# A change to a kernel

A Trainium2 kernel in raw Bass. Each change is traced through the code before it is run; then its result is given, and at the end why.

## The kernel

This version passes the check below. Parts that the changes do not touch are left out, as marked.

~~~python
from contextlib import ExitStack
import concourse.bass as bass
from concourse import mybir
F32 = mybir.dt.float32
F32R = mybir.dt.float32r
BF16 = mybir.dt.bfloat16
ACT = mybir.ActivationFunctionType
ALU = mybir.AluOpType
AX = mybir.AxisListType.X
P = 128
NB, L, D = 8, 512, 256
KD = D // P
# ... lines 13 to 16 left out
NH, DH = 16, 16
GH = 4
NG = NH // GH
KT = L // P
NT = NB * KT
SLOTS = 3
QROWS = SLOTS * DH
MPARTS = 2
SROWS = QROWS + MPARTS
HALF = P // 2
STORES = 2
LEAD = 7
BLK = 32
# ... lines 30 to 45 left out
def build(nc, x, xT, condT, cond_w, vec, up_wT, down_wT, gen_w, gen_base, gen_bias,
          wqT, wkT, wvT, woT, gate_wT, hid_wT, out_wT, outT):
    ctx = ExitStack()
    with ctx:
# ... lines 50 to 53 left out
        def pb(c, name, shape, dt=F32):
            names[0] += 1
            return c.enter_context(nc.psum_tensor(f"{name}_{names[0]}", shape, dt))
# ... lines 57 to 68 left out
        shared = sb(ctx, "shared", [P, NB * KT * D])
# ... lines 70 to 75 left out
        qo_dram = nc.dram_tensor("q_parts", [NB, NH, QROWS, L], F32, kind="Internal").ap()
        ko_dram = nc.dram_tensor("k_parts", [NB, NH, QROWS, L], F32, kind="Internal").ap()
        gen_dram = nc.dram_tensor("generated", [2, NB, P, 256], F32, kind="Internal").ap()
        den_dram = nc.dram_tensor("denominators", [NB, NH, L], F32, kind="Internal").ap()
        rec_dram = nc.dram_tensor("reciprocals", [NB, NH, L], F32, kind="Internal").ap()
        max_dram = nc.dram_tensor("maxima", [NB, NG, MPARTS, BLK, P // BLK, BLK], F32, kind="Internal").ap()
        all_stages(nc, ExitStack(), sb, pb, sem, x, xT, condT, cond_w, vec, up_wT, down_wT,
# ... lines 83 to 85 left out
def all_stages(nc, ctx, sb, pb, sem, x, xT, condT, cond_w, vec, up_wT, down_wT,
# ... lines 87 to 89 left out
    with ctx:
# ... lines 91 to 95 left out
        ssq = sb(ctx, "ssq", [P, NT])
        rms = sb(ctx, "rms", [P, NT])
        r0 = sb(ctx, "r0", [P, NT])
# ... lines 99 to 107 left out
        mx = [sb(ctx, f"mx{i}", [P, BLK]) for i in range(2)]
        mT = sb(ctx, "mT", [P, BLK])
        dens = sb(ctx, "dens", [P, NH * L // P])
# ... lines 111 to 141 left out
        vtmp = at("vtmp", [P, KT, D])
# ... lines 143 to 156 left out
        xtok = shared[:].rearrange("p (b t d) -> p b t d", b=NB, t=KT)
# ... lines 158 to 172 left out
        qring = at("qring", [P, NG, GH // 2, L], F32R)
        kring = at("kring", [P, NG, GH // 2, L], F32R)
        pbuf = [shared[:].rearrange("p (a k t) -> p a k t", a=GH, k=KT),
                at("pbuf1", [P, GH, KT, L])[:]]
        RING = NG * GH // 2 * L * 4
# ... lines 178 to 190 left out
        region(EARLY + 2 * RING, GH * KT * L * 4)
        ffn_hi[1] = at("ffn_hi1", [P, KD, L], F32R)
        ffn_lo[1] = at("ffn_lo1", [P, KD, L], F32R)
        p_hi = [at(f"p_hi{i}", [P, L], F32R) for i in range(4)]
        p_lo = [at(f"p_lo{i}", [P, L], F32R) for i in range(4)]
        sum_hi = at("sum_hi", [P, L], F32R)
        sum_lo = at("sum_lo", [P, L], F32R)
        silu = [shared[:, n * L:(n + 1) * L] for n in range(2)]
        p_f = shared[:, 2 * L:3 * L]
        xsum = shared[:, 3 * L:4 * L]
        rstd = shared[:, 4 * L:5 * L]
        d = shared[:, 5 * L:7 * L].rearrange("p (k t) -> p k t", k=KD)
        fsq = shared[:, 7 * L:9 * L].rearrange("p (k t) -> p k t", k=KD)
        region(EARLY + 2 * RING + GH * KT * L * 4, EARLY + LATE - (EARLY + 2 * RING + GH * KT * L * 4))
        vaug = at("vaug", [P, KT, NH, DH + 1])
        oaug = [at(f"oaug{i}", [P, L]) for i in range(2)]
        opk = at("opk", [P, KD, L])
        with ExitStack() as banks:
            gate_ps = pb(banks, "gate_ps", [P, FF])
            val_ps = pb(banks, "val_ps", [P, FF])
            qT_ps = pb(banks, "qT_ps", [P, KF, P], BF16)
# ... lines 212 to 222 stand in the diff
            "up0_loaded up1_loaded up2_loaded up3_loaded down_loaded norm_loaded small_loaded cond_zeroed cond_loaded xT0_loaded xT1_loaded x0_loaded xT_loaded x_loaded "
            "chunk0_loaded chunk1_loaded base_loaded consts up_hi up_lo down_abs wsum wq_chain down_q "
            "cond_ps cv cvx c3 sq_chain ssq r0sq r0 xs_f xs_hi xs gate_done gelu val_done h qchain q "
            "qT_ps qT down x1 x1T_ps x1T gen_zeroed gen_ps gen gen0_stored gen1_stored gen_loaded gend basev").split()}
        S = {n: sem(ctx, "b_" + n) for n in (
            "wv av_zeroed minus vaug_ones raw_hi raw_lo setup "
            "x1_hi x1_lo g_hi g_lo l1d_ps dn_f dn_hi dn_lo l1u_ps x2 sqa addA suma_ps lna rn "
            "t h h_hi h_lo qk_ps qk_hi qk_lo qk0_out qk1_out v_ps vtmp vaug "
            "mx_zeroed mx_ready mx_free mT m_hi m_lo max_out "
            "st_ready exp av_step oaug oden0_out oden1_out opk0_in opk1_in dens_in lnd rcp rec_out den_in on on_hi on_lo op_ps x3 "
            "sqf addF sumf_ps lnf rf").split()}
        ring = [sem(ctx, f"b_ring{g}_loaded") for g in range(NG)]
        mrow = [sem(ctx, f"b_mrow{g}_loaded") for g in range(NG)]
        F = {n: sem(ctx, "c_" + n) for n in (
            "w_hi w_lo t h gate_done silu hid_done pf p_hi p_lo out_step "
            "xb x4 added sum_hi sum_lo stat d sq ln rstd e fin stored").split()}
        block = ctx.enter_context(nc.Block())
        def up_cols(n):
            c = (n + 2) % 4 * 512
            return slice(c, c + 512)
# ... lines 243 to 246 left out
        def opening(step):
            order = [(j, i) for j in (-1, 0) for i in range(NH)]
# ... lines 249 to 254 left out
        def behind(j):
            return 2 if isinstance(j, int) and j == NB else 0
        def iterations(eng):
            for j in (1, 2):
                yield flags(j)
            with eng.Fori(3, NB - 1) as j:
                yield (j, True, True, True, True)
            for j in (NB - 1, NB):
                yield flags(j)
        def wait(eng, name, count):
            if not (isinstance(count, int) and count <= 0):
                eng.wait_ge(S[name], count)
        def wait_apart(eng, name, count, held):
            if isinstance(count, int):
                return wait(eng, name, count)
            value = eng.to_reg(count)
            eng.wait_ge(*held)
            eng.wait_ge(S[name], value)
        def one(ap, i):
            return ap[:, bass.ds(i, 1)]
        def x_of(b, k):
# ... lines 276 to 288 stand in the diff
                eng.wait_ge(S[f"opk{par}_in"], 128 * (f + 1))
            engine.tensor_tensor(opk[:], opk[:], hf[:], ALU.mult).then_inc(S["on"], 1)
        def low_heads(engine, eng, f):
            wait(eng, "on_hi", f + 1)
            engine.tensor_tensor(m_lo[:], opk[:], m_hi[:].bitcast(F32), ALU.subtract).then_inc(S["on_lo"], 1)
        ALL_SCORES = KT * NH * NB
        ALL_STEPS = 4 * NG * NB
        def batches(eng):
            yield 0, 0, True, False
            yield 1, 1, True, True
            with eng.Fori(1, NB // 2 - 1) as pair:
                for par in range(2):
                    yield 2 * pair + par, par, True, True
            yield NB - 2, 0, True, True
            yield NB - 1, 1, True, True
        stat = (av_ps, misc)
        halves = [(hh, slice(hh * L // 2, (hh + 1) * L // 2)) for hh in range(2)]
        def both(ap):
            return ap.unsqueeze(1).broadcast_to([P, KD, ap.shape[1]])
        def wait_ffn(eng, name, count):
            if not (isinstance(count, int) and count <= 0):
# ... lines 310 to 321 left out
        def _(sp):
# ... lines 323 to 340 left out
            for cc in range(2, NCHUNK):
                sp.wait_ge(A["gen_ps"], ROUNDS * (cc - 1))
                sp.dma_start(chunk[cc % 2][:], gen_w[cc]).then_inc(A[f"chunk{cc % 2}_loaded"], 16)
                if cc == 4:
                    sp.wait_ge(A["x1"], 2 * KT)
# ... lines 346 to 351 left out
            def load_ring(b, g):
                if isinstance(b, int) and b == 0:
                    sp.wait_ge(A["val_done"], NT)
                else:
                    wait_apart(sp, "st_ready", 2 * (NH * (b - 1) + GH * (g + 1)), (S["raw_lo"], 3))
                for par in range(2):
                    sp.wait_ge(S[f"qk{par}_out"], 16 * 2 * STORES * (b + 1))
                for dram, dst in ((qo_dram, qring), (ko_dram, kring)):
                    heads = dram[bass.ds(b, 1), g * GH:(g + 1) * GH, :, :].rearrange(
                        "a (c s) r q -> s (a r) c q", s=2)
                    for s in range(2):
                        sp.dma_start(dst[s * HALF:s * HALF + QROWS, g].bitcast(F32), heads[s]).then_inc(ring[g], 16)
            def store_max(b, g):
                wait(sp, "m_lo", NG * b + g + 1)
# ... lines 366 to 368 left out
            def load_max(b, g):
                wait(sp, "max_out", 16 * MPARTS * (NG * b + g + 1))
                rows = max_dram[bass.ds(b, 1), g].rearrange("a m (s r) n q -> (a m) s (r n q)", r=GH // 2 * KT)
                for s in range(2):
                    row = s * HALF + QROWS
                    sp.dma_start(qring[row:row + MPARTS, g].rearrange("m c q -> m (c q)").bitcast(F32), rows[:, s]) \
# ... lines 375 to 384 left out
            def store_heads(b, g):
                wait(sp, "oaug", NG * b + g + 1)
                if g == 0:
                    wait(sp, "on_lo", b)
                sp.dma_start(den_dram[bass.ds(b, 1), GH * g:GH * (g + 1), :].rearrange("a h q -> (a h) q"),
                             oaug[g % 2][DH:DH + 97:32, :]).then_inc(S[f"oden{g % 2}_out"], 16)
                for a in range(GH):
                    h = GH * g + a
                    sp.dma_start(opk[(h % 8) * DH:(h % 8 + 1) * DH, h // 8, :], oaug[g % 2][32 * a:32 * a + DH, :]) \
                        .then_inc(S[f"opk{g % 2}_in"], 16)
            def spread_sums(f, p):
                if p is not None:
# ... lines 397 to 403 left out
            def compact(dram, f):
                return dram[bass.ds(f, 1)].rearrange("a h (r c) -> (a h r) c", c=NH * L // P)
            def gather_sums(f):
                for half in range(2):
                    wait_apart(sp, f"oden{half}_out", 16 * NG // 2 * (f + 1), (S["raw_lo"], 3))
# ... lines 409 to 413 left out
            def key_units():
                sp.wait_ge(S["minus"], 1)
                for s in range(2):
                    for part in range(MPARTS):
                        row = s * HALF + QROWS + part
                        sp.dma_start(kring[row:row + 1].bitcast(F32), dens[0:HALF, :]).then_inc(S["setup"], 16)
            def step(j, has_a, has_p, has_b, has_f, i):
                b, p, f = j - 1, j, j - 2
                if i == 0 and has_b:
# ... lines 423 to 425 left out
                if i in (1, 5, 9) and has_b:
                    store_max(b, (i + 3) // 4)
                if i in (2, 6, 10) and has_b:
                    load_max(b, (i + 2) // 4)
                if 2 <= i < 6 and has_p:
# ... lines 431 to 437 left out
                if i == 7 and has_p:
                    load_ring(p, 0)
                    if isinstance(j, int) and j == 0:
                        key_units()
                if i == 7 and has_f:
                    spread_sums(f, p if has_p else None)
                if i == 7 and has_p:
                    load_ring(p, 1)
                if i == 10 and has_b:
                    store_heads(b, 0)
                if i == 11 and has_p:
                    load_ring(p, 2)
                if i == 11 and has_b:
                    store_heads(b, 1)
                if i == 13 and has_p:
                    store_max(p, 0)
                if i == 14 and has_p:
# ... lines 455 to 464 left out
            opening(step)(0, NH - 1)
            for turn in iterations(sp):
                for i in range(NH):
                    step(*turn, i)
                    if i in (2, 7, 10) and isinstance(turn[0], int) and turn[0] == NB:
                        load_ffn_weights((2, 7, 10).index(i))
            for i in range(NH):
# ... lines 472 to 483 left out
        def _(pool):
# ... lines 485 to 496 left out
            for m in mx:
# ... lines 498 to 500 left out
            def split_max(G, b, g):
                wait_apart(pool, "max_out", 16 * MPARTS * G, (S["mx_zeroed"], 2))
                wait_apart(pool, "mT", G + 1, (S["mx_zeroed"], 2))
                nc.gpsimd.tensor_copy(mparts[:, 0], mT[:]).then_inc(S["m_hi"], 1)
                wait_apart(pool, "m_hi", G + 1, (S["mx_zeroed"], 2))
                sub(mparts[:, 1], mT[:], mparts[:, 0].bitcast(F32)).then_inc(S["m_lo"], 1)
            def step(j, has_a, has_p, has_b, has_f, i):
                a, p, b, f = j + 1, j, j - 1, j - 2
                if i == 0 and has_p:
# ... lines 510 to 512 left out
                if isinstance(j, int) and j == 1 and i == 0:
                    pool.wait_ge(S["vaug_ones"], 1)
                if i < KT and has_b:
                    wait(pool, "vtmp", 2 * b + i // 2 + 1)
                    wait_apart(pool, "av_step", 4 * (NG * b - 1) + i + 1, (S["mx_zeroed"], 2))
                    nc.gpsimd.tensor_copy(vaug[:, i, :, 0:DH], vtmp[:, i].rearrange("p (h d) -> p h d", d=DH)) \
                        .then_inc(S["vaug"], 1)
                if i == 1 and has_a:
                    wait(pool, "g_hi", a + 1)
                    sub(g_lo[:], one(gen, a).rearrange("p a n -> p (a n)"), g_hi[:].bitcast(F32)) \
                        .then_inc(S["g_lo"], 1)
                if i == 5 and has_a:
                    wait(pool, "x1_hi", a + 1)
                    sub(m_lo[:], x_all(a), m_hi[:].bitcast(F32)).then_inc(S["x1_lo"], 1)
                if i == 8 and has_a:
                    wait(pool, "dn_hi", a + 1)
                    sub(dn_lo, tmp[:], dn_hi.bitcast(F32)).then_inc(S["dn_lo"], 1)
                if i == 9 and has_f:
                    normalise_heads(nc.gpsimd, pool, f)
                if i == 10 and has_f:
                    low_heads(nc.gpsimd, pool, f)
                if i == 12 and has_a:
                    wait(pool, "sqa", a + 1)
                    nc.gpsimd.tensor_tensor(tmp[:], hf[:, 0], hf[:, 1], ALU.add).then_inc(S["addA"], 1)
                if i == 14 and has_f:
                    wait(pool, "sqf", f + 1)
# ... lines 539 to 547 stand in the diff
                        wait_apart(pool, "addF", f + 1, (S["mx_zeroed"], 2))
                    for k in range(KD):
                        nc.gpsimd.tensor_tensor(hf[:, k], x_of(a, k), rn[:], ALU.mult).then_inc(S["t"], 1)
            for n, w in enumerate("qko"):
                wait(pool, "raw_hi", n + 1)
                sub(w_lo[w][:].rearrange("p k n -> p (k n)"), shared[:, n * 512:(n + 1) * 512],
                    w_hi[w][:].rearrange("p k n -> p (k n)").bitcast(F32)).then_inc(S["raw_lo"], 1)
            opening(step)(0, NH - 1)
            pool.wait_ge(A["down"], NT)
            nc.gpsimd.memset(vaug[:], 1.0).then_inc(S["vaug_ones"], 1)
            for turn in iterations(pool):
                for i in range(NH):
                    step(*turn, i)
            for i in range(NH):
                step(*ending, i)
        @block.scalar
        def _(act):
            act.dma_start(condw[:, 0], cond_w[0]).then_inc(A["norm_loaded"], 16)
            act.wait_ge(A["cond_zeroed"], 1)
            act.dma_start(cond_diag[0:C, 0, :], condT).then_inc(A["cond_loaded"], 16)
            act.dma_start(cond_diag[C:2 * C, 1, :], condT).then_inc(A["cond_loaded"], 16)
# ... lines 569 to 577 left out
            def squares(n0, n1):
                for n in range(n0, n1):
                    if n:
                        act.wait_ge(A["sq_chain"], n)
                    nc.scalar.activation(sq[:], xtok[:, n // KT, n % KT], ACT.Square,
# ... lines 583 to 597 left out
            squares(0, KT)
            roots(0, KT)
# ... lines 600 to 608 left out
            def evac_qT(n):
                act.wait_ge(A["qT_ps"], n + 1)
                if not (isinstance(n, int) and n == 0):
# ... lines 612 to 618 left out
            def store_round(cc, r):
                act.wait_ge(A["gen_ps"], ROUNDS * cc + r + 1)
                if not (isinstance(cc, int) and cc == 0):
# ... lines 622 to 630 left out
                act.wait_ge(wload, 64)
                for w in names:
                    n = "qko".index(w)
                    nc.scalar.activation(w_hi[w][:].rearrange("p k n -> p (k n)"), raw[:, n * 512:(n + 1) * 512],
                                         ACT.Copy).then_inc(S["raw_hi"], 1)
            def copy(out, in_):
                return nc.scalar.activation(out, in_, ACT.Copy)
            def evac_heads(b, g):
                wait(act, "av_step", 4 * (NG * b + g + 1))
                wait(act, f"opk{g % 2}_in", 64 * (2 * b + g // 2))
                wait(act, f"oden{g % 2}_out", 16 * (2 * b + g // 2))
                copy(oaug[g % 2][:], av_ps[:]).then_inc(S["oaug"], 1)
            def log_mean(out, ps, ready, count, name):
                wait(act, ready, count)
                nc.scalar.activation(out, ps, ACT.Ln, bias=eps6[:]).then_inc(S[name], 1)
            def root(out, count, ln_name, name):
                wait_apart(act, ln_name, count, (S["raw_hi"], 3))
                nc.scalar.activation(out, out, ACT.Exp, scale=-0.5).then_inc(S[name], 1)
            def inverse_root(f):
                log_mean(one(gen, f).rearrange("p a n -> p (a n)"), misc[:], "sumf_ps", f + 1, "lnf")
# ... lines 651 to 662 stand in the diff
                    if m == 0:
                        wait(act, "l1u_ps", KD * (p + 1))
                    wait(act, f"qk{m % 2}_out", 16 * STORES * (2 * p + m // 2))
                    copy(stage[m % 2][:, 0], misc[:]).then_inc(S["qk_hi"], 1)
                if i == 5 and has_a:
                    wait(act, "qk_ps", 4 * a)
                    copy(m_hi[:], x_all(a)).then_inc(S["x1_hi"], 1)
                if i in (6, 7) and has_p:
                    u = i - 6
                    wait(act, "v_ps", 2 * p + u + 1)
                    wait(act, "vaug", KT * p)
                    copy(vtmp[:, 2 * u:2 * u + 2].rearrange("p t n -> p (t n)"), misc[:]).then_inc(S["vtmp"], 1)
                if i == 8 and has_a:
                    wait(act, "l1d_ps", a + 1)
                    nc.scalar.activation(tmp[:], misc[:], ACT.Relu, bias=vecs[:, V_BD, 0:1]) \
                        .then_inc(S["dn_f"], 1)
                    wait(act, "dn_f", a + 1)
                    if has_p:
                        wait(act, "qk0_out", 16 * STORES * 2 * (p + 1))
                    copy(dn_hi, tmp[:]).then_inc(S["dn_hi"], 1)
                if i == 10 + behind(j) and has_f:
                    wait(act, "on", f + 1)
                    copy(m_hi[:], opk[:]).then_inc(S["on_hi"], 1)
                if i == 14 and isinstance(j, int) and j < 1:
                    nc.scalar.preload_act_table_set("natural_log_exp_and_others")
                if i == 14 and has_a:
                    log_mean(rn[:], misc[:], "suma_ps", a + 1, "lna")
                if i == 15 and has_f and not behind(j):
                    inverse_root(f)
                if has_b:
                    h = NH * b + i
                    g = i // GH
                    if i % GH == 0:
                        wait(act, "av_step", 4 * (NG * b + g - 1))
                    if isinstance(b, int) and b == 0 and i == 0:
                        wait(act, "raw_lo", 3)
                    for half in range(2):
# ... lines 700 to 705 stand in the diff
                    wait_apart(act, "lnd", f + 1, (S["raw_hi"], 3))
                    nc.scalar.activation(dens[:], dens[:], ACT.Exp, scale=-1.0).then_inc(S["rcp"], 1)
                if i == 0 and has_p:
                    for k in range(KD):
                        wait(act, "h", KD * p + k + 1)
                        copy(m_hi[:, k], hf[:, k]).then_inc(S["h_hi"], 1)
                if i == 1 and has_a:
                    act.wait_ge(A["gend"], a + 1 if isinstance(a, int) else NB)
                    wait(act, "l1u_ps", 2 * a)
                    copy(g_hi[:], one(gen, a).rearrange("p a n -> p (a n)")).then_inc(S["g_hi"], 1)
                if i == 14 and has_a:
                    root(rn[:], a + 1, "lna", "rn")
                if i == 11 and has_a:
                    if has_f:
                        wait(act, "on", f + 1)
                    wait_apart(act, "x2", KD * (a + 1), (S["raw_hi"], 3))
                    nc.scalar.activation(hf[:], x_all(a), ACT.Square).then_inc(S["sqa"], 1)
                if i == 13 + behind(j) and has_f:
                    wait(act, "x3", KD * (f + 1))
                    if has_a:
# ... lines 726 to 729 left out
                if i in (7, 11, 15) and has_b:
                    evac_heads(b, i // 4 - 1)
            upto = opening(step)
            for i in range(NB // 2):
                first, last = i == 0, i == NB // 2 - 1
                for c in range(2):
                    for t in range(KT):
# ... lines 737 to 742 left out
                        if not first or u >= 3:
                            evac_x1T(n - 3, (2 * i + (u - 3) // KT) if u >= 3 else 2 * i - 1, (t - 3) % KT)
# ... lines 745 to 757 left out
                        if first and u == 2:
                            act.wait_ge(A["x_loaded"], 16 * (NB - 1))
                            squares(KT, 4 * KT)
                        if first and u == 3:
                            squares(4 * KT, NT)
                            roots(KT, NT)
# ... lines 764 to 771 left out
            evac_qT(NT - 2)
            evac_x1T(NT - 3, NB - 1, 1)
            upto(0, 6)
            evac_qT(NT - 1)
            evac_x1T(NT - 2, NB - 1, 2)
            upto(0, 8)
            evac_x1T(NT - 1, NB - 1, 3)
            upto(0, NH - 1)
            for turn in iterations(act):
                for i in range(NH):
                    step(*turn, i)
            for b, par, makes, ends in batches(act):
                for f in range(KF):
                    n = KF * b + f
                    if makes:
                        wait_ffn(act, "gate_done", n + 1)
                        wait_ffn(act, "pf", n - 1)
                        nc.scalar.activation(silu[f % 2], fgate_ps[f % 2], ACT.Silu).then_inc(F["silu"], 1)
                    if isinstance(b, int) and (b, f) in ACT_LAST:
                        if ACT_LAST[b, f] in (5, 15):
                            nc.scalar.preload_act_table_set("natural_log_exp_and_others")
# ... lines 793 to 799 left out
                        wait_ffn(act, "d", b)
                        nc.scalar.activation(fsq, d, ACT.Square).then_inc(F["sq"], 1)
                    if makes:
                        wait_ffn(act, "pf", n + 1)
                        wait_ffn(act, "out_step", n - 3)
                        nc.scalar.activation(p_hi[f % 4][:], p_f, ACT.Copy).then_inc(F["p_hi"], 1)
                    if f == 2 and makes:
                        for k in range(KD):
                            wait_ffn(act, "t", KD * b + k + 1)
                            nc.scalar.activation(x_of(b, k), x_of(b, k), ACT.Identity,
                                                 bias=afob[:, k, bass.ds(b, 1)]).then_inc(F["xb"], 1)
                    if f == 5 and ends:
                        if not (isinstance(b, int) and b == 1):
                            nc.scalar.preload_act_table_set("natural_log_exp_and_others")
                        wait_ffn(act, "stat", 2 * b)
                        nc.scalar.activation(rstd, av_ps[:], ACT.Ln, bias=eps5[:]).then_inc(F["ln"], 1)
                        wait_ffn(act, "ln", b)
                        nc.scalar.activation(rstd, rstd, ACT.Exp, scale=-0.5).then_inc(F["rstd"], 1)
                    if f == 7 and ends:
                        wait_ffn(act, "e", b)
# ... lines 820 to 829 stand in the diff
                wait_ffn(act, "ln", NB + hh)
                nc.scalar.activation(rstd[:, cs], rstd[:, cs], ACT.Exp, scale=-0.5).then_inc(F["rstd"], 1)
            for hh, cs in halves:
                wait_ffn(act, "e", NB + hh)
                for k in range(KD):
                    nc.scalar.activation(xres[:, NB - 1, k, cs], d[:, k, cs], ACT.Identity, scale=w2[:, k:k + 1],
                                         bias=c3[:, k, NB - 1:NB]).then_inc(F["fin"], 1)
        @block.vector
        def _(dve):
            def scaled_x(b):
                if isinstance(b, int):
                    if b < 2:
                        dve.wait_ge(A[f"xT{b}_loaded"], 16)
                    else:
                        dve.wait_ge(A["xT_loaded"], 16 * (NB - 2))
                if not (isinstance(b, int) and b == 0):
                    dve.wait_ge(A["xs_hi"], b)
                    dve.wait_ge(A["xs"], b)
                for k in range(KD):
                    ins = nc.vector.tensor_scalar(
# ... lines 850 to 852 left out
            def low_x(b, par):
                dve.wait_ge(A["xs_hi"], b + 1)
                if not (isinstance(b, int) and b < 2):
# ... lines 856 to 863 left out
            for n in range(4):
# ... lines 865 to 869 left out
                if n == 1:
                    dve.wait_ge(A["r0sq"], 1)
                    nc.vector.reciprocal(r0[:, 0:KT], rms[:, 0:KT]).then_inc(A["r0"], 1)
            dve.wait_ge(A["down_loaded"], 16)
            nc.vector.tensor_reduce(wabs[:], down_raw, AX, ALU.add, apply_absolute_value=True) \
# ... lines 875 to 902 left out
                for k in range(KD):
                    dve.wait_ge(A["c3"], 2 + k)
                    nc.vector.tensor_scalar(c3[:, k], c3[:, k], vecs[:, V_B, k:k + 1], None, ALU.add)
            def residual(n, b, t):
                dve.wait_ge(A["down"], n + 1)
                if not (isinstance(n, int) and n == 0):
                    dve.wait_ge(A["x1T_ps"], n)
                nc.vector.scalar_tensor_tensor(
                    out=x1[:], in0=y_ps[:, 0:D], scalar=deq[:, t:t + 1],
                    in1=xtok[:, bass.ds(b, 1), t].rearrange("p a d -> p (a d)"),
                    op0=ALU.mult, op1=ALU.add).then_inc(A["x1"], 1)
            def generated(b):
                if b == 0:
                    dve.wait_ge(A["gen_loaded"], 32)
                nc.vector.scalar_tensor_tensor(out=gen[:, b], in0=gen[:, b], scalar=0.1, in1=base[:],
                                               op0=ALU.mult, op1=ALU.add).then_inc(A["gend"], 1)
            def turn_max(G, g):
                wait(dve, "mx_free", 16 * (G + 1))
                wait(dve, "m_lo", G)
                wait(dve, "mT", G)
# ... lines 923 to 938 stand in the diff
                    nc.vector.tensor_tensor(stage[m % 2][:, 1], misc[:], stage[m % 2][:, 0].bitcast(F32),
                                            ALU.subtract).then_inc(S["qk_lo"], 1)
                if i in (10, 11) and has_a:
                    k = i - 10
                    wait(dve, "l1u_ps", KD * a + k + 1)
                    nc.vector.scalar_tensor_tensor(out=x_of(a, k), in0=misc[:],
                                                   scalar=vecs[:, V_BU, k:k + 1], in1=x_of(a, k),
                                                   op0=ALU.add, op1=ALU.add).then_inc(S["x2"], 1)
                if i - behind(j) in (12, 13) and has_f:
                    k = i - behind(j) - 12
                    wait(dve, "op_ps", KD * f + k + 1)
# ... lines 950 to 959 stand in the diff
                first, last = i == 0, i == NB // 2 - 1
                for c in range(2):
                    for t in range(KT):
                        u = 4 * c + t
                        n = 8 * i + u
                        if not first or u >= 2:
                            m = u - 2
                            residual(n - 2, (2 * i + m // KT) if m >= 0 else 2 * i - 1, m % KT)
                        if n in DVE_PLAN:
                            upto(*DVE_PLAN[n])
                        dve.wait_ge(A["val_done"], n + 1)
                        dve.wait_ge(A["gelu"], n + 1)
                        dve.wait_ge(A["r0"], 1 if first and u < 4 else 2)
                        nc.vector.scalar_tensor_tensor(out=h[:], in0=val_ps[:], scalar=r0[:, bass.ds(n, 1)],
                                                       in1=gelu[:], op0=ALU.mult, op1=ALU.mult) \
                            .then_inc(A["h"], 1)
                        dve.wait_ge(A["h"], n + 1)
                        nc.vector.tensor_reduce(amax[:], h[:], AX, ALU.max, apply_absolute_value=True) \
                            .then_inc(A["qchain"], 1)
                        dve.wait_ge(A["qchain"], 5 * n + 1)
# ... lines 980 to 997 left out
                        if first and u == 3:
                            dve.wait_ge(A["r0sq"], 2)
                            nc.vector.reciprocal(r0[:, KT:NT], rms[:, KT:NT]).then_inc(A["r0"], 1)
# ... lines 1001 to 1006 left out
            residual(NT - 2, NB - 1, 2)
            upto(0, 9)
            residual(NT - 1, NB - 1, 3)
            upto(0, NH - 1)
            dve.wait_ge(A["x1T"], NT)
# ... lines 1012 to 1032 left out
            def split_weights(n):
                src, hi, lo = piece(*PIECES[n])
                if n < 4:
                    wait(dve, "st_ready", 2 * (NH * (NB - 1) + GH * 2))
                else:
                    wait(dve, "st_ready", 2 * NH * NB)
# ... lines 1039 to 1042 left out
            for turn in iterations(dve):
                for i in range(NH):
                    step(*turn, i)
                    if isinstance(turn[0], int) and turn[0] == NB:
                        if 9 <= i < 13:
                            split_weights(i - 9)
                        if i == 13:
                            wait(dve, "st_ready", 2 * (NH * (NB - 1) + GH * 3))
                            wait(dve, "vaug", KT * NB)
# ... lines 1052 to 1056 left out
            for b, par, makes, ends in batches(dve):
                for f in range(KF):
                    n = KF * b + f
                    if isinstance(b, int) and (b, f) in DVE_LAST:
# ... lines 1061 to 1097 left out
                    if f in (2, 4, 5) and not (isinstance(b, int) and b == NB - 1):
# ... lines 1099 to 1122 left out
        def _(pe):
# ... lines 1124 to 1143 left out
            def up(ps, col, par, t, split=None):
                for half in range(2):
                    if split is not None:
                        pe.wait_ge(A["up_lo"], split + half)
                    o = col + half * 512
# ... lines 1149 to 1155 left out
            def down(n):
                pe.wait_ge(A["qT"], n + 1)
                if not (isinstance(n, int) and n == 0):
# ... lines 1159 to 1162 left out
            def transpose_q(n):
                pe.wait_ge(A["q"], n + 1)
                if not (isinstance(n, int) and n == 0):
# ... lines 1166 to 1169 left out
            def transpose_x1(n):
                pe.wait_ge(A["x1"], n + 1)
                if not (isinstance(n, int) and n == 0):
# ... lines 1173 to 1176 left out
            def generate(cc, r, c):
                if r == 0:
                    pe.wait_ge(A[f"chunk{c}_loaded"], 16 * (cc // 2 + 1))
                if isinstance(cc, int) and cc == 0 and r == 0:
                    pe.wait_ge(A["wq_chain"], 1)
                else:
                    pe.wait_ge(A["gen"], ROUNDS * cc + r)
                for ct in range(4):
                    ins = nc.tensor.matmul(gen_ps[32 * ct:32 * ct + 2 * NB, :],
                                           cond_diag[:].rearrange("p a b -> p (a b)"), chunk[c][:, 4 * r + ct],
                                           start=True, stop=True)
                ins.then_inc(A["gen_ps"], 1)
            free = []
            def take_misc(name_after, count_after):
                for use in free:
                    wait(pe, *use)
                free[:] = [(name_after, count_after)]
            def product(out, stat, mov, ks):
                steps = [(k, s, m) for k in ks for s, m in hi_lo_passes(stat, mov)]
                for n, (k, s, m) in enumerate(steps):
                    ins = nc.tensor.matmul(out, s(k), m(k), start=n == 0, stop=n == len(steps) - 1)
                return ins
            def cut(t, c0, n):
                return lambda k: t[:, k, c0:c0 + n]
            moving = (cut(m_hi, 0, L), cut(m_lo, 0, L))
            def mean_square(f):
# ... lines 1203 to 1213 stand in the diff
                a, p, b, f = j + 1, j, j - 1, j - 2
                if i == 0 and not isinstance(j, int):
                    free[:] = [("lnf", j - 2)]
                elif i == 0 and j == NB - 1:
                    free[:] = [("lnf", j - 2)]
                if isinstance(j, int) and (j, i) == (-1, 7):
                    pe.wait_ge(A["gen"], ROUNDS * NCHUNK)
                if isinstance(j, int) and (j, i) == (0, 1):
                    wait(pe, "raw_lo", 3)
# ... lines 1223 to 1236 stand in the diff
                if has_b and i % GH == 0:
                    pe.wait_ge(mrow[i // GH], 32 * (b + 1))
                has_av = (has_b and i >= GH) or (has_f and i < GH)
                def weigh_values():
                    vb, vg = (b, i // GH - 1) if i >= GH else (f, NG - 1)
                    kt = i % GH
                    G = NG * vb + vg
                    if kt == 0:
                        wait(pe, "exp", 2 * GH * (G + 1))
                        wait(pe, "oaug", G)
                    if vg == 0:
                        wait(pe, "vaug", KT * vb + kt + 1)
                    for c in range(GH):
                        ins = nc.tensor.matmul(av_ps[32 * c:32 * c + DH + 1, :], vaug[:, kt, GH * vg + c, :],
                                               pbuf[vg % 2][:, c, kt, :], start=kt == 0, stop=kt == KT - 1)
                    ins.then_inc(S["av_step"], 1)
                for half in range(2):
                    if has_b:
                        wait(pe, "exp", 2 * (NH * b + i) + half - 1)
                    for kt in (2 * half, 2 * half + 1):
                        if has_b:
                            g, r = i // GH, i % 2 * HALF
# ... lines 1259 to 1266 stand in the diff
                        weigh_values()
                if 1 <= i < 5 and has_p:
                    m = i - 1
                    take_misc("qk_lo", 4 * p + m + 1)
                    n = "qk"[m // 2]
                    o = (m % 2) * P
                    wait(pe, "h_hi", KD * (p + 1))
                    for k in range(KD):
                        for w in (w_lo[n], w_hi[n]):
                            nc.tensor.matmul(misc[:], w[:, k, o:o + P], m_hi[:, k],
                                             start=k == 0 and w is w_lo[n], stop=False)
                    wait(pe, "h_lo", KD * (p + 1))
                    for k in range(KD):
                        ins = nc.tensor.matmul(misc[:], w_hi[n][:, k, o:o + P], m_lo[:, k],
                                               start=False, stop=k == KD - 1)
                    ins.then_inc(S["qk_ps"], 1)
                if i in (5, 6) and has_p:
                    take_misc("vtmp", 2 * p + i - 5 + 1)
                    for t in range(2):
                        kt = 2 * (i - 5) + t
                        for k in range(KD):
                            ins = nc.tensor.matmul(misc[:, t * D:(t + 1) * D], hf[:, k, kt * P:(kt + 1) * P],
# ... lines 1289 to 1317 left out
            for i in range(NB // 2):
                first = i == 0
                for c in range(2):
                    for t in range(KT):
# ... lines 1322 to 1350 left out
            down(NT - 2)
            upto(0, 6)
            transpose_q(NT - 1)
            transpose_x1(NT - 2)
            upto(0, 9)
            down(NT - 1)
            transpose_x1(NT - 1)
            upto(0, NH - 1)
            for turn in iterations(pe):
                for i in range(NH):
# ... lines 1361 to 1366 left out
            def gate(b, f, rows):
                n = KF * b + f
                if isinstance(b, int) and n == 0:
                    wait(pe, "mx_free", ALL_SCORES)
# ... lines 1371 to 1374 left out
                ffn_product(fgate_ps[f % 2], (lambda k: gate_hi[:, k, f * P:(f + 1) * P],
# ... lines 1376 to 1380 left out
            for i in range(GH):
                step(*ending, i)
            wait(pe, "exp", 2 * NH * NB)
            for b, par, makes, ends in batches(pe):
                rows = (lambda k: ffn_hi[par][:, k], lambda k: ffn_lo[par][:, k])
                for f in range(KF):
                    n = KF * b + f
                    if makes and not (isinstance(b, int) and n < 2):
                        gate(b, f, rows)
                    if isinstance(b, int) and (b, f) == (0, 2):
                        mean_square(NB - 2)
                    if isinstance(b, int) and (b, f) in PE_LAST:
# ... lines 1393 to 1399 left out
                    if makes and f >= 2 or ends and f < 2:
                        g = (f - 2) % KF
                        wait_ffn(pe, "p_lo", n - 1)
                        if isinstance(b, int) and b == 0 and g in (0, KF // 2):
# ... lines 1404 to 1412 left out
                    if f in (2, 5) and ends:
                        if isinstance(b, int) and b == 1:
                            wait(pe, "oaug", NG * NB)
# ... lines 1416 to 1470 left out
~~~

## The check

Each version is built for the chip and then run in the instruction-level simulator with its race detector on. The run must end, and the outputs must be finite and agree with the reference within bounds. A version can fail by a data race, a semaphore race, a deadlock, NaN or inf, wrong values, a read of memory that it has not written, or a refusal by the build. The simulator fills memory that was never written with NaN and refuses most reads of bytes that still belong to an earlier tile. The race detector takes semaphore waits and drains, with what follows from them, as order. Queue order serves between TensorE's matmuls and transposes, except in the row-tile case below; on another engine it does not order a compute instruction's write after an earlier compute instruction's read, whatever the distance. It also counts as data races, when nothing orders them, two engines on one PSUM bank and 32-partition quadrant, reads included; two matmuls from different row tiles of one tiling mode into one bank and quadrant; and two Pool instructions in which different Q7 cores both read or both write the same 16 partitions, the cores being counted from each operand's start partition. A wait on an engine's compute instruction covers its earlier compute instructions. Most reads of SBUF or PSUM bytes last written under another tensor's name are refused, padding included.

## Change 1, to the kernel above

~~~diff
--- before.py
+++ after.py
@@ -212,11 +212,12 @@
             y_ps = pb(banks, "y_ps", [P, D + D])
             x1T_ps = pb(banks, "x1T_ps", [P, KD, 2 * P])
             gen_ps = pb(banks, "gen_ps", [P, 512])
-        mx_ps = [pb(ctx, f"mx_ps{i}", [P, L]) for i in range(2)]
+        mx_ps = pb(ctx, "mx_ps", [P, 2, L])
         st_ps = [pb(ctx, f"st_ps{i}", [P, 2, L]) for i in range(2)]
         av_ps = pb(ctx, "av_ps", [P, L])
         misc = pb(ctx, "misc_ps", [P, L])
-        fgate_ps = [mx_ps[n][:] for n in range(2)]
+        fgate_ps = [mx_ps[:, n] for n in range(2)]
+        wide_ps = [mx_ps, st_ps[0]]
         fhid_ps = [st_ps[n][:, 0] for n in range(2)]
         fout_ps = [st_ps[n][:, 1] for n in range(2)]
         A = {n: sem(ctx, "a_" + n) for n in (
@@ -276,13 +277,18 @@
             return one(xres, b)[:, :, k].rearrange("p a t -> p (a t)")
         def x_all(b):
             return one(xres, b).rearrange("p a k t -> p (a k) t")
-        def head_of(j, i):
-            return (j - 1, i + LEAD) if i + LEAD < NH else (j, i + LEAD - NH)
-        def has_max(i, has_p, has_b):
-            return has_b if i + LEAD < NH else has_p
-        def split_group(i):
-            h = (i + LEAD) % NH
-            return h // GH if h % GH == GH - 1 else None
+        def heads_of(j, i, has_p, has_b):
+            if isinstance(j, int) and j == 0:
+                return [(0, i + LEAD - NH)] if 0 <= i + LEAD - NH < GH else []
+            if isinstance(j, int) and j == 1 and GH + 2 * i < LEAD + i + 1:
+                return [(0, GH + 2 * i), (0, GH + 2 * i + 1)]
+            if i + LEAD < NH:
+                return [(j - 1, i + LEAD)] if has_b else []
+            return [(j, i + LEAD - NH)] if has_p else []
+        def is_wide(j):
+            return isinstance(j, int) and j == 0
+        def groups_of(heads):
+            return [(mb, h // GH) for mb, h in heads if h % GH == GH - 1]
         def normalise_heads(engine, eng, f):
             wait(eng, "den_in", 32 * (f + 1))
             for par in range(2):
@@ -539,9 +545,8 @@
                     if has_a:
                         wait(pool, "suma_ps", a + 1)
                     nc.gpsimd.tensor_tensor(tmp[:], hf[:, 0], hf[:, 1], ALU.add).then_inc(S["addF"], 1)
-                if has_max(i, has_p, has_b) and split_group(i) is not None:
-                    mb, h = head_of(j, i)
-                    split_max(NG * mb + split_group(i), mb, split_group(i))
+                for mb, g in groups_of(heads_of(j, i, has_p, has_b)):
+                    split_max(NG * mb + g, mb, g)
                 if i == NH - 1 and has_a:
                     wait_apart(pool, "rn", a + 1, (S["mx_zeroed"], 2))
                     if has_f:
@@ -651,12 +656,15 @@
                 root(one(gen, f).rearrange("p a n -> p (a n)"), f + 1, "lnf", "rf")
             def step(j, has_a, has_p, has_b, has_f, i):
                 a, p, b, f = j + 1, j, j - 1, j - 2
-                if i == 0 and has_p:
+                def scale_rows():
                     for k in range(KD):
                         wait(act, "t", KD * p + k + 1)
                         nc.scalar.activation(hf[:, k], hf[:, k], ACT.Identity,
                                              scale=cv[:, C_GA, k, bass.ds(p, 1)],
                                              bias=cv[:, C_BA, k, bass.ds(p, 1)]).then_inc(S["h"], 1)
+                opens = isinstance(j, int) and j == 1
+                if i == 0 and has_p and not opens:
+                    scale_rows()
                 if 2 <= i < 6 and has_p:
                     m = i - 2
                     wait(act, "qk_ps", 4 * p + m + 1)
@@ -700,6 +708,8 @@
                         wait(act, "st_ready", 2 * h + half + 1)
                         nc.scalar.activation(pbuf[g % 2][:, i % GH, 2 * half:2 * half + 2], st_ps[half][:],
                                              ACT.Exp, scale=float(DH) ** -0.5).then_inc(S["exp"], 1)
+                if i == 0 and has_p and opens:
+                    scale_rows()
                 if i == 5 and has_f:
                     wait_apart(act, "dens_in", 16 * (f + 1), (S["raw_hi"], 3))
                     nc.scalar.activation(dens[:], dens[:], ACT.Ln).then_inc(S["lnd"], 1)
@@ -820,10 +830,10 @@
                         for k in range(KD):
                             nc.scalar.activation(x_of(b - 1, k), d[:, k], ACT.Identity, scale=w2[:, k:k + 1],
                                                  bias=c3[:, k, bass.ds(b - 1, 1)]).then_inc(F["fin"], 1)
+            nc.scalar.preload_act_table_set("natural_log_exp_and_others")
             for hh, cs in halves:
                 wait_ffn(act, "d", NB + hh)
                 nc.scalar.activation(fsq[:, :, cs], d[:, :, cs], ACT.Square).then_inc(F["sq"], 1)
-            nc.scalar.preload_act_table_set("natural_log_exp_and_others")
             for hh, cs in halves:
                 wait_ffn(act, "stat", 2 * NB + 1 + hh)
                 nc.scalar.activation(rstd[:, cs], stat[hh][:, cs], ACT.Ln, bias=eps5[:]).then_inc(F["ln"], 1)
@@ -923,16 +933,23 @@
                 nc.vector.transpose(mT[:], mx[g % 2][:]).then_inc(S["mT"], 1)
             def step(j, has_a, has_p, has_b, has_f, i):
                 a, p, b, f = j + 1, j, j - 1, j - 2
-                def take_maxima(tiles):
-                    if has_max(i, has_p, has_b):
-                        mb, h = head_of(j, i)
-                        for qt in tiles:
-                            wait(dve, "mx_ready", KT * (NH * mb + h) + qt + 1)
-                            col = (h % 2 * (GH // 2) + h % GH // 2) * KT + qt
-                            nc.vector.tensor_reduce(mx[h // GH % 2][:, col:col + 1], mx_ps[qt % 2][:], AX,
+                heads = heads_of(j, i, has_p, has_b)
+                maxima = [(mb, h, qt) for mb, h in heads for qt in range(KT)]
+                def take_maxima(some):
+                    for mb, h, qt in some:
+                        n = KT * (NH * mb + h) + qt
+                        col = (h % 2 * (GH // 2) + h % GH // 2) * KT + qt
+                        if is_wide(j):
+                            if qt % 2:
+                                wait(dve, "mx_ready", n + 1)
+                                nc.vector.tensor_reduce(mx[0][:, col - 1:col + 1], wide_ps[n // 2 % 2][:], AX,
+                                                        ALU.max).then_inc(S["mx_free"], 2)
+                        else:
+                            wait(dve, "mx_ready", n + 1)
+                            nc.vector.tensor_reduce(mx[h // GH % 2][:, col:col + 1], mx_ps[:, qt % 2], AX,
                                                     ALU.max).then_inc(S["mx_free"], 1)
-                early = 1 if i in (1, 2, 10) else 2
-                take_maxima(range(early))
+                early = 1 if i in (1, 2, 10) and not is_wide(j) else 2
+                take_maxima(maxima[:early])
                 if 2 <= i < 6 and has_p:
                     m = i - 2
                     wait(dve, "qk_hi", 4 * p + m + 1)
@@ -950,10 +967,9 @@
                     nc.vector.scalar_tensor_tensor(out=x_of(f, k), in0=misc[:],
                                                    scalar=cv[:, C_AA, k, bass.ds(f, 1)], in1=x_of(f, k),
                                                    op0=ALU.mult, op1=ALU.add).then_inc(S["x3"], 1)
-                take_maxima(range(early, KT))
-                if has_max(i, has_p, has_b) and split_group(i) is not None:
-                    mb, h = head_of(j, i)
-                    turn_max(NG * mb + split_group(i), split_group(i))
+                take_maxima(maxima[early:])
+                for mb, g in groups_of(heads):
+                    turn_max(NG * mb + g, g)
             upto = opening(step)
             dve.wait_ge(S["mx_zeroed"], 2)
             for i in range(NB // 2):
@@ -1203,11 +1219,16 @@
                 take_misc("lnf", f + 1)
                 wait(pe, "addF", f + 1)
                 nc.tensor.matmul(misc[:], mean_w[:], tmp[:], start=True, stop=True).then_inc(S["sumf_ps"], 1)
-            def max_scores(mb, h, qt):
+            def max_scores(mb, h, qt, wide):
                 n = KT * (NH * mb + h) + qt
-                wait(pe, "mx_free", n - 1)
                 r = h % 2 * HALF
-                nc.tensor.matmul(mx_ps[qt % 2][:], qring[r:r + QROWS, h // GH, h % GH // 2, qt * P:(qt + 1) * P],
+                if wide:
+                    wait(pe, "mx_free", n // 2 * 2 - 2)
+                    out = wide_ps[n // 2 % 2][:, qt % 2]
+                else:
+                    wait(pe, "mx_free", n - 1)
+                    out = mx_ps[:, qt % 2]
+                nc.tensor.matmul(out, qring[r:r + QROWS, h // GH, h % GH // 2, qt * P:(qt + 1) * P],
                                  kring[r:r + QROWS, h // GH, h % GH // 2, :], start=True, stop=True) \
                     .then_inc(S["mx_ready"], 1)
             def step(j, has_a, has_p, has_b, has_f, i):
@@ -1223,14 +1244,15 @@
                     pe.wait_ge(S["wv"], 1)
                 if isinstance(j, int) and (j, i) == (0, NH - LEAD):
                     pe.wait_ge(A["gelu"], NT)
+                    pe.wait_ge(A["h"], NT)
                 if isinstance(j, int) and (j, i) == (1, 0):
                     pe.wait_ge(S["setup"], 16 * 2 * MPARTS)
                     pe.wait_ge(S["av_zeroed"], 1)
-                    pe.wait_ge(A["h"], NT)
+                    wait(pe, "mx_free", KT * GH)
                     pe.wait_ge(A["qT"], NT)
                     pe.wait_ge(A["x1"], NT)
-                if has_max(i, has_p, has_b):
-                    mb, h = head_of(j, i)
+                heads = heads_of(j, i, has_p, has_b)
+                for mb, h in heads:
                     mg = h // GH
                     if h % GH == 0 or (isinstance(j, int) and j == 0 and i == NH - LEAD):
                         pe.wait_ge(ring[mg], 64 * (mb + 1))
@@ -1259,8 +1281,8 @@
                             ins = nc.tensor.matmul(st_ps[half][:, kt % 2],
                                                    kring[r:r + SROWS, g, i % GH // 2, kt * P:(kt + 1) * P],
                                                    qring[r:r + SROWS, g, i % GH // 2, :], start=True, stop=True)
-                        if has_max(i, has_p, has_b):
-                            max_scores(mb, h, kt)
+                        for m in range(kt * len(heads), (kt + 1) * len(heads)):
+                            max_scores(*heads[m // KT], m % KT, is_wide(j))
                     if has_b:
                         ins.then_inc(S["st_ready"], 1)
                     if half == 0 and has_av:
~~~

### Trace

1. The hunks in order.
 - PSUM: `mx_ps` becomes one tensor `[P, 2, L]`. `fgate_ps` slices it, and `wide_ps = [mx_ps, st_ps[0]]`.
 - Schedule helpers: `heads_of`, `is_wide` and `groups_of` replace `head_of`, `has_max` and `split_group`.
 - Pool: `split_max` loops over the finished groups.
 - ACT: `scale_rows()` moves behind the exps at j=1, i=0.
 - ACT tail: `preload_act_table_set` moves ahead of the Squares.
 - DVE: `take_maxima` works over a list, and the wide form takes two banks per reduce with `mx_free` +2. `turn_max` loops over groups.
 - PE: `max_scores` gains `wide`. The `A["h"]` wait moves to (0, 9), and a wait for `mx_free` 16 appears at (1, 0).
 - PE: the inner loop spreads `len(heads)` heads over kt.

2. PSUM space and shape. `[P, 2, L]` fp32 is 4 KiB per partition, two banks, the same as the two former tensors. With st_ps 4, av 1 and misc 1 the sum is 8 banks. Each matmul output `mx_ps[:, qt % 2]` or `wide_ps[..][:, qt % 2]` is 512 fp32, one bank. The wide reduce reads `[P, 2, L]` over X into two columns `col - 1:col + 1`, with one PSUM input. The shapes are legal.

3. Does wide use st_ps[0] before its earlier user is finished? By the order of the opening allocations its banks appear to be those of val_ps, which `h` on DVE reads. At (0, NH-LEAD) = (0, 9) PE now waits `A["gelu"]` NT and `A["h"]` NT before the first wide matmul. PE has already issued `transpose_q(NT - 1)`, which waits q NT, and q follows h in that trip. The moved wait therefore adds no cycle, and the reuse is closed by `pe.wait_ge(A["h"], NT)`.

4. Wide trips at j=0. `0 <= i + 7 - 16 < 4` gives i = 9..12, heads 0..3, one per step.
 - Head 0: n=0,1 write wide_ps[0], wait count -2, skipped. n=2,3 write wide_ps[1], count 0, skipped.
 - Head 1: n=4,5 wait `mx_free` 2, the reduce of n=0,1. n=6,7 wait 4.
 - Head 3: n=14,15 wait 12, which covers n=10,11, the last user of wide_ps[1].
 - DVE waits `mx_ready` n+1 at odd qt, so both banks are complete.
 After head 3 `mx_ready` = 16 and `mx_free` = 16. `turn_max(0)` asks for 16. At (1, 0) PE waits `mx_free` KT * GH = 16 before st_ps[0] is written by the scores. The hand-back holds.

5. Does the j=1 catch-up end where the steady rule takes over? The rule is `GH + 2 * i < LEAD + i + 1`, so 4 + 2i < 8 + i, hence i < 4.
 - i=0: heads 4, 5. i=1: heads 6, 7. i=2: heads 8, 9. i=3: 10 < 11 holds, heads 10, 11.
 - i=4: 12 < 12 is false. `i + LEAD < NH` is 11 < 16, so `[(j - 1, i + LEAD)]` = (0, 11), and has_b is true for b=0.
 - i=5..8: heads 12..15.
 Head 11 appears at i=3 and again at i=4. The steady head after i=2 would have been 10 alone, so the last doubled step goes one head too far. Batch 0 gets 4 + 8 + 5 = 17 heads.

6. What the repeat does on PE. In step 3, head 11 has n = 44..47. The waits are `mx_free` n-1, the last being 46 for n=47. In step 4 the same n = 44 is issued into `mx_ps[:, 0]` behind only `mx_free` >= 43. That bank last held n=46, whose DVE read brings `mx_free` to 47. PE knows only 46.

7. Could another PE wait between them cover the read of n=46? After the halves of step 3, `take_misc` waits on the earlier use, `qk_lo` for m=1. DVE issues that in step 3 between `take_maxima(maxima[:early])` and `take_maxima(maxima[early:])`. With early = 2 only head 10, qt 0,1 come before it, and head 11 comes behind. At the head of step 4, `mrow[1]` follows group 1, whose maxima ended in step 1. The `exp` wait of 7 goes through ACT and `st_ready`, not through those DVE reads. The printed lines give no order, so PE may write bank 0 while DVE reads it.

8. What the repeat does on DVE. Step 4 waits `mx_ready` 45..48. The first pass of head 11 already brought it to 48, so all four waits pass with no order on the second matmuls, and DVE reads a bank PE is writing. The Trainium skill's PSUM page says two engines on one bank and quadrant at once is a collision, not arbitrated. `mx_ready` and `mx_free` then stay 4 too high, so PE's `mx_free` n-1 guard for head 12 onward admits a write before the bank's read.

9. The group side. `groups_of` returns (0, 2) in both steps, since 11 % 4 == 3. The first `turn_max(2)` transposes `mx[0]` into mT. In step 4 DVE writes `mx[0]` columns again with no `mT` wait between, a write after an earlier read on the same queue. The second `turn_max(2)` waits `mx_free` 48, `m_lo` 2 and `mT` 2, all possibly met already, and rewrites mT while Pool may be in `split_max(2)` reading it, because m_lo 3 is not asked for. These are further unordered accesses.

10. Can it stop instead? The counts only run high and every wait is `wait_ge`, so the duplicate blocks nothing. The repeated values are the same product, so a wrong number is not met before the races.

11. Remaining places. `scale_rows` after the exps at (1, 0): PE's step 0 scores need ring and mrow, while `h_hi` is first needed by PE at i=1, so no cycle is visible. The early preload precedes Squares; the Trainium skill names only exp and ln as members of that set, though it says cheap functions fill every set. `ring[2]` is loaded from step (0, 11), ahead of head 8 at (1, 2).

12. Forecast: the check stops at a data race around (1, 3) and (1, 4), on mx_ps or on mx[0]/mT, because head 11 of batch 0 is scored twice and the counters no longer order its bank reuse. The DVE rewrite of `mx[0]` and the `mx_ready` waits already met do not depend on timing. They outrank any later effect.

Verdict before the run: it fails with a data race (chance of passing: 4 in 100).

### Result

The version failed with a data race.

~~~text
PsumBankConflict: PSUM bank conflict (core 0): DVE READ(mx_ps_41) and the earlier PE WRITE(mx_ps_41) both use PSUM bank 0, partitions 0-31, and nothing orders them: the earlier instruction is PE instruction #1567 and engine DVE is only synchronized with PE instructions through #1558.
Prior Instruction I-7979 :  PE Matmult wait:S[b_mx_free]>=43 out=[dt.float32@mx_ps_41_set:[[1024, 128], [1, 512]]] in=[dt.float32r@kring_96_set+264704:[[4096, 48], [1, 512]], dt.float32r@qring_95_set+264704:[[4096, 48], [1, 128]]] start_tensor_calc=True stop_tensor_calc=True tile_size=(64, 128) tile_position=(64, 0)  update:S[b_mx_ready]++1
Current Instruction I-4263 : DVE TensorReduce wait:S[b_mx_ready]>=47 out=[dt.float32@mx0_29_set+14:[[32, 128], [1, 1]]] in=[dt.float32@mx_ps_41_set:[[1024, 128], [1, 512]]] op=AluOpType.max axis=AxisListType.X  update:S[b_mx_free]++1
~~~

## Trying a fix

Steps 5 to 7 found it: PE #1567, waiting mx_free 43, is head 11's repeated n=44. It overtakes the DVE read of n=46, whose mx_ready 47 reaches only #1558. Every engine shares `heads_of`, so its bound must give each head once; the steady rule takes over at i=3.

~~~diff
--- before.py
+++ after.py
@@ -281,5 +281,5 @@
             if isinstance(j, int) and j == 0:
                 return [(0, i + LEAD - NH)] if 0 <= i + LEAD - NH < GH else []
-            if isinstance(j, int) and j == 1 and GH + 2 * i < LEAD + i + 1:
+            if isinstance(j, int) and j == 1 and GH + 2 * i < LEAD + i:
                 return [(0, GH + 2 * i), (0, GH + 2 * i + 1)]
             if i + LEAD < NH:
~~~

The bound 4 + 2i < 7 + i leaves three doubled steps, heads 4 to 9; the steady rule then gives 10 to 15, so batch 0 has 16 heads and 64 counts. Each group turns once, and the `mT` wait of group 1 precedes group 2's columns. The remaining risk is a fault hidden behind this one: the moved `scale_rows`, the early table preload or the reuse of `st_ps[0]`. Their printed waits appear sufficient, so passing is likely. Chance of passing: 88 in 100.

The patched version passed the check.

The run confirms that, with `LEAD + i`, the check meets neither the bank conflict nor any fault behind it; the patched version was not run on a chip. The patch cures the fault, adds no wait, and gives up only the fourth doubled step. "Every engine shares `heads_of`" is false: the printed calls are `heads = heads_of(j, i, has_p, has_b)` on DVE and PE, and one inside `groups_of` on Pool. The other hunks were not tested alone.

## Why change 1 failed

The deciding rule, one engine at a time on a PSUM bank and quadrant unless something orders them, stands in the check and on the Trainium skill's PSUM page. Before the change `head_of` gave one head per step, each once, so `mx_free` >= n - 1 named the bank's last read. A chip could be harmed if the two accesses meet in time: that page reports an error and wrong data (not run here).

The trace in hindsight. Steps 5 to 7 decided it and hold: step 5 ran both rules to their meeting point, step 6 named the pair of accesses, and step 7 closed the other PE waits that could have ordered it. The further races of steps 8 and 9 follow from the same repeat; the patched version does not have them, since head 11 occurs once. Step 3's mapping of `st_ps[0]` onto `val_ps` rested on the order of the printed allocations and on the width `FF`, whose definition is left out; the patched version's pass is in keeping with steps 3, 4 and 11, for the simulator only.

To carry over. Where a schedule gains a catch-up phase that doubles its items, list every item through the first steps of the steady rule and check that each occurs once, since counters derived from the item number lose their meaning on a repeat.
